# A change to a kernel

A Trainium2 kernel in raw Bass. Each change is traced through the code before it is run; then its result is given, and at the end why.

## The inputs

From the reference program:

~~~python
kernel_name = 'mk_xattn_ffn_d2_seqx_r8_7a8386'
~~~

The reference program's inputs, by name, type and shape:

~~~text
x: float32 [8, 128, 128]
ctx_768: float32 [8, 128, 96]
L0_xattn_Wq: float32 [128, 512]
L0_xattn_Wk: float32 [96, 512]
L0_xattn_Wv: float32 [96, 512]
L0_xattn_Wo: float32 [512, 128]
L0_xattn_bo: float32 [128]
L0_ffn_Wg: float32 [128, 8]
L0_ffn_W1: float32 [8, 128, 256]
L0_ffn_W2: float32 [8, 128, 256]
L0_ffn_W3: float32 [8, 256, 128]
L1_xattn_Wq: float32 [128, 128]
L1_xattn_bq: float32 [128]
L1_xattn_Wk: float32 [96, 128]
L1_xattn_bk: float32 [128]
L1_xattn_Wv: float32 [96, 128]
L1_xattn_bv: float32 [128]
L1_xattn_Wo: float32 [128, 128]
L1_xattn_bo: float32 [128]
L1_ffn_k0: bool [256, 512]
L1_ffn_k1: bool [512, 512]
L1_ffn_k2: bool [512, 128]
L1_ffn_s0: float32 []
L1_ffn_s1: float32 []
L1_ffn_s2: float32 []
~~~

## The kernel

This version passes the check below. Parts that the changes do not touch are left out, as marked.

~~~python
from contextlib import ExitStack
import concourse.bass as bass
from concourse import mybir
F32 = mybir.dt.float32
F32R = mybir.dt.float32r
I32 = mybir.dt.int32
U32 = mybir.dt.uint32
U8 = mybir.dt.uint8
ALU = mybir.AluOpType
ACT = mybir.ActivationFunctionType
X = mybir.AxisListType.X
P = 128
NB = 8
NP = NB // 2
TG = 512
NT = NB * P // TG
C = 128
# ... lines 18 to 22 left out
E = 8
# ... lines 24 to 26 left out
NG = 4
# ... lines 28 to 33 left out
def program(nc, a, out):
    with ExitStack() as ctx:
        def sb(name, shape, dt=F32):
            return ctx.enter_context(nc.sbuf_tensor(name, shape, dt))
        def sem(name):
            return ctx.enter_context(nc.semaphore(name))
        x_sb = sb("x_sb", [P, NB, C])
# ... lines 41 to 44 left out
        warm = sb("warm", [P, 1])
        ctxT = sb("ctxT", [CK1, NB * P])
        ctxT_hi = sb("ctxT_hi", [CK1, NB * P], F32R)
        ctxT_lo = sb("ctxT_lo", [CK1, NB * P], F32R)
        stats = sb("stats", [P, NB, 6])
        meanvar = sb("meanvar", [P, NB, 2])
        ve = sb("ve", [P, NB])
# ... lines 52 to 57 stand in the diff
        w_raw = sb("w_raw", [P, 2, I0])
        wq0, wk0, w12 = w_raw[:, 0, :], w_raw[0:CK, 1, :], w_raw
        wq0_hi = sb("wq0_hi", [C, I0], F32R)
        wq0_lo = sb("wq0_lo", [C, I0], F32R)
        wk0_hi = sb("wk0_hi", [CK1, I0], F32R)
        wk0_lo = sb("wk0_lo", [CK1, I0], F32R)
        wv0 = sb("wv0", [CK, I0])
# ... lines 65 to 77 left out
        wg = sb("wg", [C, E])
        wg_hi = sb("wg_hi", [C, E], F32R)
        wg_lo = sb("wg_lo", [C, E], F32R)
        lg = sb("lg", [P, NB, E])
# ... lines 82 to 84 left out
        iota_e = sb("iota_e", [P, NB, E])
# ... lines 86 to 89 left out
        pick = sb("pick", [P, 2, NB, E])
        picked = sb("picked", [P, 2, NB, E])
        comb = sb("comb", [P, E, NB])
# ... lines 93 to 106 left out
        ones_r = sb("ones_r", [2, TG], F32R)
# ... lines 108 to 112 left out
        part = sb("part", [P, 2, TG], F32R)
        k_st = sb("k_st", [P, NG, NB * P], F32R)
        k_bd = sb("k_bd", [P, 2, NG, 4, P], F32R)
        q_st = sb("q_st", [P, 2, NG, P], F32R)
# ... lines 117 to 128 left out
        scale = sb("scale", [P, 3])
        scale2 = sb("scale2", [P, 3])
        h_c = sb("h_c", [P, 2, F1 // P, TG], F32R)
# ... lines 132 to 134 left out
        lgT = kT0[0:E, 3, :]
# ... lines 136 to 138 left out
        q_all = h_c[:, :, :, :].rearrange("p s k n -> p (s k n)").rearrange("p (g n) -> p g n", g=NG)
# ... lines 140 to 148 left out
        ps = ctx.enter_context(nc.psum_tensor("ps", [P, 8, 512], F32))
        M0 = 6
        NK1 = 2 * NP
        LN_BANK = ((M0, 5), (4, M0 + 1), (3, M0 + 1), (0, M0 + 1))
        ld_x, ld_ctx, ld_v0, ld_w0, ld_w1, ld_d = (sem(n) for n in ("ld_x", "ld_ctx", "ld_v0", "ld_w0", "ld_w1", "ld_d"))
        ld_up = [sem("ld_up0"), sem("ld_up1")]
        ld_down = [sem("ld_down0"), sem("ld_down1")]
        stored = sem("stored")
        const_ok, zeros_ok, split_w0, split_w1, masks = (sem(n) for n in (
            "const_ok", "zeros_ok", "split_w0", "split_w1", "masks"))
# ... lines 159 to 166 stand in the diff
                                    "oT_ps", "oT", "wo", "x"))
        g_T, g_lT, g_ps, g_lg, g_top, g_idx, g_f, g_d, g_e, g_s, g_w, g_pick, g_sel, g_ok = (
            sem("g_" + n) for n in ("T", "lT", "ps", "lg", "top", "idx", "f", "d", "e", "s", "w", "pick", "sel", "ok"))
        b_hi, b_lo, b_h, b_g, b_silu, b_u, b_y, b_acc = (
            sem("b_" + n) for n in ("hi", "lo", "h", "g", "silu", "u", "y", "acc"))
        k1_ps, k1_part, k1_st, v1_ps, v1_ok = (sem(n) for n in ("k1_ps", "k1_part", "k1_st", "v1_ps", "v1_ok"))
        c_q_ps, c_part, c_q, c_k, c_qs, c_v, c_s, c_max, c_sub, c_exp, c_pt_ps, c_pt, c_o, c_ov, c_ovT, c_rs, c_norm, \
            c_oT_ps, c_oT, c_wo, c_x = (
                sem("c_" + n) for n in ("q_ps", "part", "q", "k", "qs", "v", "s", "max", "sub", "exp", "pt_ps", "pt", "o",
                                        "ov", "ovT", "rs", "norm", "oT_ps", "oT", "wo", "x"))
        d_w, d_ps, d_relu_a, d_relu_v, d_yT, d_hi, d_lo, d_lo_p, d_y, d_yT_ps, d_x = (
            sem("d_" + n) for n in ("w", "ps", "relu_a", "relu_v", "yT", "hi", "lo", "lo_p", "y", "yT_ps", "x"))
# ... lines 179 to 185 left out
        def diagonal(j, half, column):
            flat = v_bd[j].rearrange("p h c -> p (h c)")
            first = half * 8 * P + column
            return bass.AP(tensor=flat.tensor, offset=flat.offset + first, ap=[flat.ap[0], [P + 8, 8], [1, 8]])
        block = ctx.enter_context(nc.Block())
        @block.sync
        def _(sp):
            sp.dma_start(ctx_sb[:, :, :], A["ctx_768"].rearrange("b t c -> t b c")).then_inc(ld_ctx, 16)
            sp.dma_start(wv0[:, :], A["L0_xattn_Wv"]).then_inc(ld_v0, 16)
            sp.dma_start(x_sb[:, :, :], A["x"].rearrange("b t c -> t b c")).then_inc(ld_x, 16)
# ... lines 196 to 204 left out
            for dst, src in ((k0_i[:, :, :], A["L1_ffn_k0"].rearrange("(k p) c -> p k c", p=P)),
                             (k1_i[:, :, :], A["L1_ffn_k1"].rearrange("(k p) c -> p k c", p=P)),
                             (k2_i[:, :, :], A["L1_ffn_k2"].rearrange("(k p) c -> p k c", p=P)),
                             (scale[:, 0:1], row(A["L1_ffn_s0"], P)), (scale[:, 1:2], row(A["L1_ffn_s1"], P)),
                             (scale[:, 2:3], row(A["L1_ffn_s2"], P))):
# ... lines 210 to 219 left out
            with sp.Fori(1, E // 2) as i:
# ... lines 221 to 231 left out
        def _(pool):
            step = [0]
            def chain(ins):
                step[0] += 1
                ins.then_inc(pool_step, 1)
                pool.wait_ge(pool_step, step[0])
            def ln_root(s, t):
                pool.wait_ge(ln_seed, s)
                bs = slice(4 * t, 4 * t + 4)
                v, y, h, z = ve[:, bs], rs[:, bs], nt[:, bs], nu[:, bs]
                chain(pool.tensor_tensor(h, y, y, ALU.mult))
                chain(pool.tensor_tensor(h, h, v, ALU.mult))
                chain(pool.tensor_scalar(z, h, -10.0 / 3, None, ALU.add))
                chain(pool.tensor_tensor(z, z, h, ALU.mult))
                chain(pool.tensor_scalar(z, z, 5.0, None, ALU.add))
                chain(pool.tensor_tensor(y, z, y, ALU.mult))
                chain(pool.tensor_tensor(h, y, y, ALU.mult))
                chain(pool.tensor_tensor(h, h, v, ALU.mult))
                chain(pool.tensor_scalar(h, h, -0.5 * 0.375 ** 3, 1.5 * 0.375, ALU.mult, ALU.add))
                pool.tensor_tensor(y, h, y, ALU.mult).then_inc(ln_rs, 1)
            def ln_scale(s, t):
                pool.wait_ge(ln_rs, s)
                for b in range(4 * t, 4 * t + 4):
                    pool.tensor_scalar(xn[:, b, :], x_sb[:, b, :], meanvar[:, b, 0:1], rs[:, b:b + 1],
                                       ALU.subtract, ALU.mult).then_inc(ln_xn, 1)
            pool.memset(ones[:, :], 1.0).then_inc(const_ok, 1)
            chain(pool.memset(ident[:, :], 0.0))
            chain(pool.memset(zero[:, :], 0.0))
# ... lines 260 to 265 left out
            chain(pool.iota(iota_e[:, :, :], [[0, NB], [1, E]], base=0, channel_multiplier=0,
# ... lines 267 to 269 left out
            for w, hi, lo in ((wk0, wk0_hi, wk0_lo), (wq0, wq0_hi, wq0_lo)):
                rows = w.shape[0]
                chain(pool.tensor_copy(hi[0:rows, :], w))
                pool.tensor_tensor(lo[0:rows, :], w, f32(hi[0:rows, :]), ALU.subtract).then_inc(split_w0, 1)
            pool.wait_ge(ld_x, 16)
            for b in range(NB):
                pool.wait_ge(ln_xn, b + 1)
                pool.tensor_tensor(x_sb[:, b, :], x_sb[:, b, :], bo0[:, :], ALU.add).then_inc(xb0, 1)
            pool.wait_ge(ld_w1, 16 * 8)
            def split_repeated(w, hi, lo):
                chain(pool.tensor_copy(stacked(hi), repeated(w)))
                pool.tensor_tensor(stacked(lo), repeated(w), stacked(f32(hi)), ALU.subtract).then_inc(split_w1, 1)
            pool.wait_ge(k0_ps, NC0 * NT)
            split_repeated(wk1, wk1_hi, wk1_lo)
            pool.memset(f32(ones_r[:, :]), 1.0).then_inc(split_w1, 1)
            chain(pool.memset(block_of[:, :], 1.0))
            chain(pool.affine_select(out=block_of[:, :], in_=block_of[:, :], compare_op=ALU.is_ge, fill=0.0, base=0,
                                     pattern=[[-32, 4]], channel_multiplier=1))
            chain(pool.affine_select(out=block_of[:, :], in_=block_of[:, :], compare_op=ALU.is_ge, fill=0.0, base=31,
                                     pattern=[[32, 4]], channel_multiplier=-1))
            def split_expert(e, buf):
                pool.wait_ge(ld_up[buf], (e - buf) * 16 + 32)
                if not isinstance(e, int) or e >= 2:
# ... lines 293 to 300 left out
            pool.tensor_scalar(d1_w[:, :, :], k1_u[:, :, :], 2.0, -1.0, ALU.mult, ALU.add).then_inc(d_w, 1)
            pool.tensor_scalar(d2_w[:, :, :], k2_u[:, :, :], 2.0, -1.0, ALU.mult, ALU.add).then_inc(d_w, 1)
            pool.wait_ge(a_q_ps, 2 * NP)
# ... lines 304 to 312 left out
            with pool.Fori(1, E // 2) as i:
                for buf in range(2):
                    split_expert(i * 2 + buf, buf)
            def stage_k(b, j):
                keys = f32(k_st[:, :, bass.ds(b * P, P)]).unsqueeze(2).to_broadcast([P, NG, 4, P])
                blocks = block_of[:, :].unsqueeze(1).unsqueeze(3).to_broadcast([P, NG, 4, P])
                pool.tensor_tensor(k_bd[:, j, :, :, :], keys, blocks, ALU.mult).then_inc(c_k, 1)
# ... lines 320 to 324 left out
                    pool.tensor_copy(diagonal(j, half, 0), src).then_inc(c_v, 1)
            pool.wait_ge(zeros_ok, 7)
            pool.wait_ge(v1_ok, NT)
            pool.wait_ge(k1_st, 2)
            for j in range(2):
                stage_k(j, j)
                stage_v(j, j)
# ... lines 332 to 338 stand in the diff
                pool.wait_ge(c_s, p * 8 - 4)
                pool.wait_ge(k1_st, NK1)
                stage_k(p * 2, 0)
                pool.wait_ge(c_q, NG * NT)
                stage_q(p * 2, 0)
                pool.wait_ge(c_o, p * 8 - 4)
                stage_v(p * 2, 0)
# ... lines 346 to 351 left out
            ln_scale(3, 0)
# ... lines 353 to 359 left out
        def _(pe):
            def split3(dst, w_hi, w_lo, x_hi, x_lo, start=True, stop=True):
                pe.matmul(dst, w_hi, x_hi, start=start, stop=False)
                pe.matmul(dst, w_hi, x_lo, start=False, stop=False)
                return pe.matmul(dst, w_lo, x_hi, start=False, stop=stop)
            def ln_transposes(s, t):
                for k in range(4):
                    pe.wait_ge(ln_xn, NB * s + 4 * t + k + 1)
                    ins = pe.transpose(ps[:, LN_BANK[s][t], k * P:(k + 1) * P], xn[:, 4 * t + k, :], ident[:, :])
                ins.then_inc(ln_ps, 1)
# ... lines 370 to 385 left out
            def k0_keys(t, k, bank):
                sl = slice(t * TG, (t + 1) * TG)
                split3(ps[:, bank, :], wk0_hi[0:CK, k * P:(k + 1) * P], wk0_lo[0:CK, k * P:(k + 1) * P],
# ... lines 389 to 399 left out
            def a_queries(p):
                for m in range(2):
                    for k in (2 * m, 2 * m + 1):
                        ins = split3(ps[:, M0 + m, (k % 2) * 2 * P:(k % 2 + 1) * 2 * P],
# ... lines 404 to 406 left out
            def a_scores(p, j):
                for h in range(H0):
                    if isinstance(p, int) and p == 0 and j == 0 and h % 4 == 0:
# ... lines 410 to 415 left out
            def a_probs_turn(p, j):
# ... lines 417 to 419 left out
                elif isinstance(p, int) and p == 0:
# ... lines 421 to 433 left out
            def a_out_turn(p, j):
                if isinstance(p, int) and p == NP - 1:
                    pe.wait_ge(v1_ok, 1)
                pe.wait_ge(a_norm, p * 2 + j + 1)
                for k in range(NC0):
                    ins = pe.transpose(ps[:, M0 + j, k * P:(k + 1) * P], o_sb[:, j, k * P:(k + 1) * P], ident[:, :])
                ins.then_inc(a_oT_ps, 1)
            def a_out(p, j):
                pe.wait_ge(a_oT, p * 2 + j + 1)
                for k in range(NC0):
                    ins = pe.matmul(ps[:, M0 + j, 0:C], oT[:, j, k * P:(k + 1) * P], wo0[:, k, :],
                                    start=(k == 0), stop=(k == NC0 - 1))
                ins.then_inc(a_wo, 1)
            def a_step(p, first, last):
                a_probs_turn(p, 0)
                if not last:
                    if first:
# ... lines 451 to 454 left out
                else:
                    pe.wait_ge(a_x, p * 2)
                    for b in range(NB):
                        ins = pe.matmul(ps[:, M0 if b < 4 else 1, (b % 4) * C:(b % 4 + 1) * C],
# ... lines 459 to 477 left out
            pe.wait_ge(ln_lo, 1)
            pe.wait_ge(ln_hi, 1)
# ... lines 480 to 485 left out
            pe.wait_ge(ln_lo, NT)
            pe.wait_ge(ln_hi, NT)
# ... lines 488 to 490 left out
            k0_keys(1, 2, M0)
            k0_keys(1, 3, M0 + 1)
            pe.wait_ge(v0_ok, NB)
            a_step(0, True, False)
            with pe.Fori(1, NP - 1) as p:
                a_step(p, False, False)
            a_step(NP - 1, False, True)
            def k1_keys(i, m):
                for k in range(2):
                    gs, cols = slice((2 * m + k) * P, (2 * m + k + 1) * P), bass.ds(i * 2 * P, 2 * P)
                    ins = split3(ps[:, M0 + m, k * 2 * P:(k + 1) * 2 * P], wk1_hi[:, gs], wk1_lo[:, gs],
                                 ctxT_hi[:, cols], ctxT_lo[:, cols])
# ... lines 503 to 509 stand in the diff
                    v = q * NH + c
                    if not (isinstance(q, int) and q == 0):
                        pe.wait_ge(b_u, v - 1)
                    sl = slice(t * TG, (t + 1) * TG)
                    for half, bank, s in ((0, c, b_h), (HID, 2 + c, b_g)):
                        w = slice(half + c * P, half + (c + 1) * P)
                        split3(ps[:, bank, :], w12_hi[:, buf, w], w12_lo[:, buf, w],
# ... lines 517 to 521 left out
                    for c in range(NH):
                        ins = pe.matmul(ps[:, 4 + slot, k * C:(k + 1) * C], uT[:, slot, c, k * P:(k + 1) * P],
                                        w3[:, buf, c, :], start=(c == 0), stop=(c == NH - 1))
                ins.then_inc(b_y, 1)
            pe.wait_ge(ln_lo, 2 + 1)
            pe.wait_ge(b_lo, 1)
            pe.wait_ge(v1_ok, NT)
# ... lines 529 to 534 stand in the diff
            pe.wait_ge(g_lT, NT)
            for b in range(NB):
# ... lines 537 to 545 stand in the diff
                b_down(i * 4 + 1, 1, 0, i)
                b_hidden(i * 4 + 3, 1, 1)
                k1_keys(i, 1)
                b_down(i * 4 + 2, 0, 1, i)
                pe.wait_ge(b_lo, i * 2 + 3)
# ... lines 551 to 567 stand in the diff
                pe.wait_ge(ln_lo, 2 * NT + t + 1)
                pe.wait_ge(ln_hi, 2 * NT + t + 1)
                if n > NG:
                    pe.wait_ge(c_q, n)
                gs, sl = slice(g * P, (g + 1) * P), slice(t * TG, (t + 1) * TG)
                split3(ps[:, bank, :], wq1_hi[:, gs], wq1_lo[:, gs], xT_hi[:, sl], xT_lo[:, sl], stop=False)
                pe.matmul(ps[:, bank, :], bq1_s[:, gs], ones_r[:, :], start=False, stop=True).then_inc(c_q_ps, 1)
            def c_scores(p, u):
# ... lines 576 to 579 left out
                if isinstance(n, int) and n < 8:
# ... lines 581 to 587 left out
                if not (isinstance(p, int) and n < 4):
# ... lines 589 to 591 left out
            def c_turn(p, u):
                pe.wait_ge(c_exp, p * 8 + (u + 1))
                for h in range(4):
                    ins = pe.transpose(ps[:, 4 + u % 2, h * P:(h + 1) * P], sh1[:, u % 4, h * P:(h + 1) * P], ident[:, :])
                ins.then_inc(c_pt_ps, 1)
            def c_values(p, u, first):
                j, half = u // 4, u % 4 // 2
                pe.wait_ge(c_pt, p * 8 + (u + 1))
                if u % 4 == 0:
                    pe.wait_ge(c_v, p * 4 + (2 * j + 2))
                    if not (first and isinstance(p, int)):
                        pe.wait_ge(c_x, p * 2 + (j - 1))
                    elif j == 1:
                        pe.wait_ge(c_q, NG * NT)
                for h in range(4):
                    hh = 4 * (u % 4) + h
                    ins = pe.matmul(ps[:, M0 + j, half * P:(half + 1) * P], v_bd[j][:, hh, :],
                                    sh1T[:, u % 4, h * P:(h + 1) * P], start=(hh % 8 == 0), stop=(hh % 8 == 7))
                ins.then_inc(c_o, 1)
            def c_tail(b, j, stage):
                if stage == 0:
                    pe.wait_ge(c_ov, b + 1)
                    for half in range(2):
                        ins = pe.transpose(ps[:, M0 + j, (2 + half) * P:(3 + half) * P], ov[:, half * P:(half + 1) * P],
                                           ident[:, :])
                    ins.then_inc(c_ovT, 1)
                elif stage == 1:
                    pe.wait_ge(c_norm, b + 1)
                    pe.transpose(ps[:, M0 + j, 0:P], o1[:, :], ident[:, :]).then_inc(c_oT_ps, 1)
                else:
                    pe.wait_ge(c_oT, b + 1)
                    pe.matmul(ps[:, M0 + j, P:P + C], o1T[:, :], wo1[:, :], start=True, stop=True).then_inc(c_wo, 1)
            def d_unit(n):
                layer, t, m = D_ORDER[n]
                sl, ms = slice(t * TG, (t + 1) * TG), slice(m * P, (m + 1) * P)
                if n == 0:
                    pe.wait_ge(d_w, 3)
                if layer == 0:
                    pe.wait_ge(ln_lo, 3 * NT + t + 1)
                    pe.wait_ge(ln_hi, 3 * NT + t + 1)
# ... lines 632 to 636 left out
                if n >= 4:
                    pe.wait_ge(d_relu_a if n % 2 == 0 else d_relu_v, (n - 4) // 2 + 1)
                for i, (w_, x_) in enumerate(terms):
                    if layer > 0 and i % 2 == 0:
                        made = D_ORDER.index((layer - 1, t, i // 2))
                        pe.wait_ge(d_lo_p if made in (0, 2) else d_lo, made // 2 + 1 if made < 4 else made - 1)
                    ins = pe.matmul(ps[:, (n + 1) % 4, :], w_, x_, start=(i == 0), stop=(i == len(terms) - 1))
# ... lines 644 to 656 stand in the diff
                        c_tail(p * 2, 0, u - 4)
                    if last and u == 4:
                        ln_transposes(3, 0)
                    if last and u >= 6:
                        d_unit(2 * u - 12)
                        d_unit(2 * u - 11)
            pe.wait_ge(masks, 12)
            for n in range(NG):
# ... lines 665 to 672 stand in the diff
            c_step(NP - 1, False, True)
            c_tail(NB - 1, 1, 0)
            c_tail(NB - 1, 1, 1)
            c_tail(NB - 1, 1, 2)
            for n in range(4, len(D_ORDER)):
                if n == 6:
                    ln_transposes(3, 1)
# ... lines 680 to 686 left out
        def _(act):
            def table(function):
                act.activation(warm[:, :], zero[:, :], function)
            def ln_hi_copy(s, t):
                act.wait_ge(ln_ps, NT * s + t + 1)
                sl = slice(t * TG, (t + 1) * TG)
                act.activation(xT_hi[:, sl], ps[:, LN_BANK[s][t], :], ACT.Copy).then_inc(ln_hi, 1)
            for t in range(NT):
                act.wait_ge(ctxT_ps, t + 1)
                act.activation(ctxT[0:CK, t * TG:(t + 1) * TG], ps[0:CK, t, :], ACT.Copy).then_inc(ctxT_f, 1)
            act.wait_ge(const_ok, 3)
            act.wait_ge(ctxT_f, NT)
            for b in range(NB):
                act.wait_ge(v0_ps, b + 1)
                act.activation(v0[:, b, :], ps[:, 4 + b % 2, :], ACT.Copy).then_inc(v0_ok, 1)
                if b < NT:
                    sl = slice(b * TG, (b + 1) * TG)
                    act.activation(ctxT_hi[:, sl], ctxT[:, sl], ACT.Copy).then_inc(ctxT_h, 1)
            ln_hi_copy(0, 0)
            for k in (0, 2):
                act.wait_ge(k0_ps, k + 1)
                act.activation(kT0[:, k, 0:TG], ps[:, k, :], ACT.Copy).then_inc(k0_ok_a, 1)
            ln_hi_copy(0, 1)
            def a_query_copy(n):
                act.wait_ge(zeros_ok, 1)
                for m in range(2):
                    act.wait_ge(a_q_ps, n + m + 1)
                    act.activation(q_od[64:P, 2 * m:2 * m + 2, :],
                                   ps[64:P, M0 + m, :].rearrange("p (k t) -> p k t", k=2), ACT.Copy,
                                   scale=D0 ** -0.5).then_inc(a_qo, 1)
            def a_exp_heads(p, j):
                act.wait_ge(a_max, p * 2 + j + 1)
                for h in range(H0):
                    ins = act.activation(probs[:, j, h, :], ps[:, 2 * j + h // 4, (h % 4) * P:(h % 4 + 1) * P], ACT.Exp,
                                         bias=negmax[:, j, h:h + 1], scale=1.0, accum_out=sums[:, j, h:h + 1])
                ins.then_inc(a_exp, 1)
            def a_oT_copy(p, j):
                act.wait_ge(a_oT_ps, p * 2 + j + 1)
                act.activation(oT[:, j, :], ps[:, M0 + j, :], ACT.Copy).then_inc(a_oT, 1)
            def a_step(p, last):
# ... lines 727 to 730 left out
                act.activation(probsT[:, 1, 4:8, :].rearrange("p h k -> p (h k)"), ps[:, 5, :], ACT.Copy).then_inc(a_pt_a, 1)
                if last:
                    for k in range(NT):
# ... lines 734 to 736 left out
                        act.activation(v1[:, 4 * k:4 * k + 4, :], ps[:, 1 if k else M0, :].rearrange("p (b c) -> p b c", c=C),
                                       ACT.Copy).then_inc(v1_ok, 1)
                a_oT_copy(p, 0)
                a_oT_copy(p, 1)
                if last:
                    ln_hi_copy(1, 0)
# ... lines 743 to 746 left out
            with act.Fori(0, NP - 1) as p:
                a_step(p, False)
            a_step(NP - 1, True)
            table(ACT.Silu)
            def b_silu_step(q):
                for c in range(NH):
                    v = q * NH + c
                    act.wait_ge(b_h, v + 1)
                    if not (isinstance(q, int) and q == 0):
# ... lines 756 to 799 stand in the diff
            def c_turn_copy(p, u):
                act.wait_ge(c_pt_ps, p * 8 + (u + 1))
                act.activation(sh1T[:, u % 4, :], ps[:, 4 + u % 2, :], ACT.Copy).then_inc(c_pt, 1)
            def c_tail(b, j, stage):
                if stage == 0:
                    act.wait_ge(c_o, b * 4 + 4)
                    act.activation(ov[:, :], ps[:, M0 + j, 0:2 * P], ACT.Copy).then_inc(c_ov, 1)
                elif stage == 2:
                    act.wait_ge(c_oT_ps, b + 1)
                    act.activation(o1T[:, :], ps[:, M0 + j, 0:P], ACT.Copy).then_inc(c_oT, 1)
            def c_step(p, first, last):
                for u in range(8):
                    if u < 3 and not first:
# ... lines 813 to 824 stand in the diff
                layer, t, m = D_ORDER[n]
                act.wait_ge(d_ps, n + 1)
                if n == 0:
                    act.wait_ge(masks, 3)
                act.activation(h_at[layer, t][:, 0, m, :], ps[:, (n + 1) % 4, :], ACT.Relu,
                               scale=scale2[:, layer:layer + 1]).then_inc(d_hi, 1)
                if n % 2 == 0:
                    if n >= 8:
                        act.wait_ge(d_lo, n - 5)
# ... lines 834 to 841 stand in the diff
            c_step(NP - 1, False, True)
            d_evacuate(0)
            c_tail(NB - 1, 1, 0)
            d_evacuate(1)
            c_tail(NB - 1, 1, 2)
            for n in range(2, 16):
                if n == 5:
                    ln_hi_copy(3, 1)
                d_evacuate(n)
            for t in range(NT):
                act.wait_ge(d_ps, 16 + t + 1)
                act.activation(yT[:, t, :], ps[:, 1 + t, :], ACT.Copy, scale=scale[:, 2:3]).then_inc(d_yT, 1)
        @block.vector
        def _(dve):
            nwt = [0]
            def ln_stats(b):
                dve.bn_stats(stats[:, b:b + 1, :].rearrange("p o s -> p (o s)") if isinstance(b, int) else
                             stats[:, bass.ds(b, 1), :].rearrange("p o s -> p (o s)"),
                             x_sb[:, b, :] if isinstance(b, int) else
                             x_sb[:, bass.ds(b, 1), :].rearrange("p o c -> p (o c)")).then_inc(ln_st, 1)
            def newton(ins):
                nwt[0] += 1
                ins.then_inc(ln_nw, 1)
                dve.wait_ge(ln_nw, nwt[0])
            def ln_moments(s, t):
                for b in range(4 * t, 4 * t + 4):
                    dve.wait_ge(ln_st, NB * s + b + 1)
                    dve.bn_aggr(meanvar[:, b, :], stats[:, b, :]).then_inc(ln_mv, 1)
            def ln_guess(s, t):
                bs = slice(4 * t, 4 * t + 4)
                ln_moments(s, t)
                dve.wait_ge(ln_mv, NB * s + 4 * t + 4)
                newton(dve.tensor_scalar(ve[:, bs], meanvar[:, bs, 1], EPS, None, ALU.add))
                newton(dve.tensor_scalar(nt[:, bs].bitcast(I32), ve[:, bs].bitcast(I32), 1, None, ALU.logical_shift_right))
                ins = dve.tensor_scalar(rs[:, bs].bitcast(I32), nt[:, bs].bitcast(I32), -1.0, float(RSQRT_SEED), ALU.mult, ALU.add)
                return ins
            def ln_seed_pool(s, t):
                ln_guess(s, t).then_inc(ln_seed, 1)
            def ln_root(s, t):
                bs = slice(4 * t, 4 * t + 4)
                newton(ln_guess(s, t))
                newton(dve.tensor_tensor(nt[:, bs], rs[:, bs], rs[:, bs], ALU.mult))
                newton(dve.tensor_tensor(nu[:, bs], nt[:, bs], ve[:, bs], ALU.mult))
                newton(dve.scalar_tensor_tensor(nt[:, bs], nu[:, bs], -10.0 / 3, nu[:, bs], ALU.add, ALU.mult))
                newton(dve.scalar_tensor_tensor(rs[:, bs], nt[:, bs], 5.0, rs[:, bs], ALU.add, ALU.mult))
                newton(dve.tensor_tensor(nt[:, bs], rs[:, bs], rs[:, bs], ALU.mult))
                newton(dve.scalar_tensor_tensor(nu[:, bs], nt[:, bs], -0.5 * 0.375 ** 3, ve[:, bs], ALU.mult, ALU.mult))
                newton(dve.scalar_tensor_tensor(rs[:, bs], nu[:, bs], 1.5 * 0.375, rs[:, bs], ALU.add, ALU.mult))
            def ln_scale(t):
                for b in range(4 * t, 4 * t + 4):
                    dve.tensor_scalar(xn[:, b, :], x_sb[:, b, :], meanvar[:, b, 0:1], rs[:, b:b + 1],
                                      ALU.subtract, ALU.mult).then_inc(ln_xn, 1)
            def ln_low(s, t):
                dve.wait_ge(ln_hi, NT * s + t + 1)
                sl = slice(t * TG, (t + 1) * TG)
                dve.tensor_tensor(xT_lo[:, sl], ps[:, LN_BANK[s][t], :], f32(xT_hi[:, sl]), ALU.subtract).then_inc(ln_lo, 1)
# ... lines 898 to 901 left out
            ln_scale(0)
            for t in range(NT):
                dve.wait_ge(ctxT_h, t + 1)
                sl = slice(t * TG, (t + 1) * TG)
                dve.tensor_tensor(ctxT_lo[:, sl], ctxT[:, sl], f32(ctxT_hi[:, sl]), ALU.subtract).then_inc(ctxT_ok, 1)
            ln_root(0, 1)
            ln_scale(1)
            def k0_copy(t, k, bank):
                dve.wait_ge(k0_ps, NC0 * t + k + 1)
                dve.tensor_copy(kT0[:, k, t * TG:(t + 1) * TG], ps[:, bank, :]).then_inc(k0_ok_v, 1)
            ln_low(0, 0)
            k0_copy(0, 1, 1)
            k0_copy(0, 3, 3)
            def small_weights():
                dve.wait_ge(ld_d, 16 * 6)
                dve.tensor_tensor(d0_w[:, :], k0_u[:, 0, :], k0_u[:, 1, :], ALU.subtract).then_inc(d_w, 1)
                dve.tensor_scalar(scale2[:, :], scale[:, :], 2.0, None, ALU.mult).then_inc(masks, 1)
                dve.wait_ge(masks, 1)
                dve.tensor_scalar(scale2[:, 0:1], scale2[:, 0:1], 2.0, None, ALU.mult).then_inc(masks, 1)
                dve.wait_ge(ld_w0, 16 * 5)
                dve.tensor_copy(wg_hi[:, :], wg[:, :]).then_inc(masks, 1)
                dve.wait_ge(masks, 3)
                dve.tensor_tensor(wg_lo[:, :], wg[:, :], f32(wg_hi[:, :]), ALU.subtract).then_inc(masks, 1)
            def stack_masks():
                dve.wait_ge(const_ok, 4)
                dve.tensor_scalar(bit_i[:, 0:1], row_i[:, :], 4, 1, ALU.logical_shift_right, ALU.bitwise_and).then_inc(masks, 1)
                dve.tensor_scalar(bit_i[:, 1:2], row_i[:, :], 3, 1, ALU.logical_shift_right, ALU.bitwise_and).then_inc(masks, 1)
                dve.tensor_scalar(bit_i[:, 2:3], row_i[:, :], 0, 1, ALU.logical_shift_right, ALU.bitwise_and).then_inc(masks, 1)
                dve.wait_ge(masks, 7)
                dve.tensor_copy(is_lo[:, :], bit_i[:, :]).then_inc(masks, 1)
                dve.wait_ge(masks, 8)
                dve.tensor_scalar(sign[:, :], is_lo[:, :], -2.0, 1.0, ALU.mult, ALU.add).then_inc(masks, 1)
                dve.wait_ge(masks, 9)
                dve.wait_ge(ld_w1, 16 * 8)
                dve.tensor_scalar(bq1_r[:, :], bq1[:, :], sign[0:2, 2:3], None, ALU.mult).then_inc(masks, 1)
                dve.wait_ge(masks, 10)
                dve.scalar_tensor_tensor(bq1_p[:, :], bq1[:, :], is_lo[0:2, 2:3], f32(bq1_r[:, :]), ALU.mult, ALU.add).then_inc(masks, 1)
                dve.wait_ge(masks, 11)
                dve.tensor_copy(stacked(bq1_s), repeated(bq1_p)).then_inc(masks, 1)
            def a_query_copy(n):
                for m in range(2):
                    dve.wait_ge(a_q_ps, n + m + 1)
                    dve.tensor_scalar(q_ev[0:64, 2 * m:2 * m + 2, :],
                                      ps[0:64, M0 + m, :].rearrange("p (k t) -> p k t", k=2), D0 ** -0.5, None,
                                      ALU.mult).then_inc(a_qe, 1)
# ... lines 947 to 955 left out
            def a_normalise(p, j):
# ... lines 957 to 960 left out
                dve.tensor_tensor(o_sb[:, j, :].rearrange("p (h d) -> p h d", d=D0),
                                  ps[:, 2 * j, :].rearrange("p (h d) -> p h d", d=D0),
                                  rsum[:, j, :].unsqueeze(2).to_broadcast([P, H0, D0]), ALU.mult).then_inc(a_norm, 1)
            def a_residual(p, j):
                dve.wait_ge(a_wo, p * 2 + j + 1)
                xs = x_sb[:, bass.ds(p * 2 + j, 1), :].rearrange("p o c -> p (o c)")
                dve.tensor_tensor(xs, ps[:, M0 + j, 0:C], xs, ALU.add).then_inc(a_x, 1)
            def a_step(p, first, last):
                a_probsT_copy(p, 0)
                if first:
# ... lines 971 to 985 left out
                else:
                    dve.wait_ge(ln_rs, 1)
                    ln_scale(0)
                a_residual(p, 0)
                if last:
                    ln_low(1, 0)
                a_residual(p, 1)
            a_query_copy(0)
            ln_low(0, 1)
# ... lines 995 to 999 left out
            k0_copy(1, 2, M0)
            k0_copy(1, 3, M0 + 1)
            dve.wait_ge(xb0, NB)
            a_step(0, True, False)
            with dve.Fori(1, NP - 1) as p:
                a_step(p, False, False)
            a_step(NP - 1, False, True)
# ... lines 1007 to 1010 left out
            ln_scale(1)
            ln_low(1, 1)
            def b_gate(q, slot):
                for c in range(NH):
# ... lines 1015 to 1017 left out
                    dve.tensor_tensor(uT[:, slot, c, :], ps[:, 2 + c, :], silu[:, c, :], ALU.mult).then_inc(b_u, 1)
            def b_add(q, slot, e, t, before):
                dve.wait_ge(b_y, q + 1)
                dve.wait_ge(b_acc, before)
                for k in range(4):
                    b = 4 * t + k
                    ins = dve.scalar_tensor_tensor(x_sb[:, b, :], ps[:, 4 + slot, k * C:(k + 1) * C],
                                                   comb[:, bass.ds(e, 1), b:b + 1].rearrange("p o b -> p (o b)"),
# ... lines 1026 to 1037 stand in the diff
            for b in range(NB):
                dve.max(top[:, b, :], lg[:, b, :]).then_inc(g_top, 1)
            for b in range(NB):
                dve.wait_ge(g_top, b + 1)
                dve.max_index(topi[:, b, :], top[:, b, :], lg[:, b, :]).then_inc(g_idx, 1)
            dve.wait_ge(g_top, NB)
            dve.tensor_tensor(gd[:, :], top[:, :, 1], top[:, :, 0], ALU.subtract).then_inc(g_d, 1)
            dve.wait_ge(g_idx, NB)
# ... lines 1046 to 1048 left out
            dve.tensor_scalar(gw[:, 0, :], gw[:, 1, :], -1.0, 1.0, ALU.mult, ALU.add).then_inc(g_w, 1)
            dve.wait_ge(g_f, 1)
            dve.wait_ge(g_w, 2)
            for k in range(2):
                dve.tensor_tensor(pick[:, k, :, :], iota_e[:, :, :], topf[:, :, k:k + 1].to_broadcast([P, NB, E]),
                                  ALU.is_equal).then_inc(g_pick, 1)
            for k in range(2):
                dve.wait_ge(g_pick, k + 1)
                dve.tensor_tensor(picked[:, k, :, :], pick[:, k, :, :], gw[:, k, :].unsqueeze(2).to_broadcast([P, NB, E]),
                                  ALU.mult).then_inc(g_sel, 1)
            dve.wait_ge(g_sel, 2)
            for t in range(NT):
                bs = slice(4 * t, 4 * t + 4)
                dve.tensor_tensor(comb[:, :, bs].rearrange("p e b -> p b e"), picked[:, 0, bs, :], picked[:, 1, bs, :],
# ... lines 1063 to 1069 stand in the diff
                b_gate(q + 3, 1)
                k1_stack(i, 1)
                b_add(q + 2, 0, e + 1, 0, q + 3)
# ... lines 1073 to 1080 stand in the diff
            b_add(q + 2, 0, E - 1, 0, q + 3)
            dve.wait_ge(b_acc, q + 5)
            for b in range(4):
                ln_stats(b)
            b_gate(q + 3, 1)
            ln_root(2, 0)
# ... lines 1087 to 1093 stand in the diff
            def c_query_stack(n):
                g, t = n % NG, n // NG
                dve.wait_ge(c_part, n + 1)
                dve.scalar_tensor_tensor(q_all[:, g, t * TG:(t + 1) * TG], ps[:, g if t == 0 else M0 + 1, :],
                                         is_lo[:, 0:1], f32(part[:, n % 2, :]), ALU.mult, ALU.add).then_inc(c_q, 1)
            ln_seed_pool(2, 1)
            for n in range(NG):
                c_query_stack(n)
            def c_shift(p, u):
# ... lines 1103 to 1106 left out
                if not (isinstance(p, int) and n < 4):
# ... lines 1108 to 1111 left out
            def c_tail(b, j, stage):
                if stage == 1:
                    dve.wait_ge(c_ovT, b + 1)
                    o = ps[:, M0 + j, 2 * P:4 * P].rearrange("p (a s h d) -> p a s h d", a=2, s=2, d=D1)
                    dve.reciprocal(rsum1[:, :].rearrange("p (a h) -> p a h", a=2), o[:, :, 1, :, 0]).then_inc(c_rs, 1)
                    dve.wait_ge(c_rs, b + 1)
                    dve.tensor_tensor(o1[:, :].rearrange("p (a h d) -> p a h d", a=2, d=D1), o[:, :, 0, :, :],
                                      rsum1[:, :].rearrange("p (a h) -> p a h", a=2).unsqueeze(3)
                                      .to_broadcast([P, 2, 8, D1]), ALU.mult).then_inc(c_norm, 1)
                elif stage == 3:
                    dve.wait_ge(c_wo, b + 1)
                    xs = x_sb[:, bass.ds(b, 1), :].rearrange("p o c -> p (o c)")
                    dve.tensor_tensor(xs, ps[:, M0 + j, P:P + C], xs, ALU.add).then_inc(c_x, 1)
                    dve.wait_ge(c_x, b + 1)
                    ln_stats(b)
            def c_step(p, first, last):
# ... lines 1128 to 1147 stand in the diff
                c_step(p, False, False)
            c_step(NP - 1, False, True)
            def d_whole(n):
                dve.wait_ge(d_hi, n + 1)
                if n >= 8:
                    dve.wait_ge(d_lo, n - 5)
                layer = D_ORDER[n][0]
                dve.tensor_scalar(relu[:, n % 4, :], ps[:, (n + 1) % 4, :], scale2[:, layer:layer + 1], 0.0,
                                  ALU.mult, ALU.max).then_inc(d_relu_v, 1)
# ... lines 1157 to 1169 left out
            ln_scale(1)
            for n in range(4, 16):
                if n == 5:
                    ln_low(3, 1)
# ... lines 1174 to 1176 left out
            for t in range(NT):
                dve.wait_ge(d_yT_ps, t + 1)
                dve.tensor_tensor(fin[:, t, :], ps[:, 4 + t, :],
                                  x_sb[:, 4 * t:4 * t + 4, :].rearrange("p b c -> p (b c)"), ALU.add).then_inc(d_x, 1)
# ... lines 1181 to 1203 left out
~~~

## The check

Each version is built for the chip and then run in the instruction-level simulator with its race detector on. The run must end, and the outputs must be finite and agree with the reference within bounds. A version can fail by a data race, a semaphore race, a deadlock, NaN or inf, wrong values, a read of memory that it has not written, or a refusal by the build. The simulator fills memory that was never written with NaN and refuses most reads of bytes that still belong to an earlier tile. The race detector takes semaphore waits and drains, with what follows from them, as order. Queue order serves between TensorE's matmuls and transposes, except in the row-tile case below; on another engine it does not order a compute instruction's write after an earlier compute instruction's read, whatever the distance. It also counts as data races, when nothing orders them, two engines on one PSUM bank and 32-partition quadrant, reads included; two matmuls from different row tiles of one tiling mode into one bank and quadrant; and two Pool instructions in which different Q7 cores both read or both write the same 16 partitions, the cores being counted from each operand's start partition. A wait on an engine's compute instruction covers its earlier compute instructions. Most reads of SBUF or PSUM bytes last written under another tensor's name are refused, padding included.

## Change 1, to the kernel above

~~~diff
--- before.py
+++ after.py
@@ -52,6 +52,7 @@
         rs = sb("rs", [P, NB])
         nt = sb("nt", [P, NB])
         nu = sb("nu", [P, NB])
+        nm = sb("nm", [P, NB])
         xn = sb("xn", [P, NB, C])
         xT_hi = sb("xT_hi", [P, NB * P], F32R)
         xT_lo = sb("xT_lo", [P, NB * P], F32R)
@@ -159,8 +160,8 @@
         pool_step = sem("pool_step")
         ctxT_ps, ctxT_f, ctxT_h, ctxT_ok = (sem(n) for n in ("ctxT_ps", "ctxT_f", "ctxT_h", "ctxT_ok"))
         k0_ps, k0_ok_a, k0_ok_v, v0_ps, v0_ok = (sem(n) for n in ("k0_ps", "k0_ok_a", "k0_ok_v", "v0_ps", "v0_ok"))
-        ln_st, ln_mv, ln_nw, ln_seed, ln_rs, ln_xn, ln_ps, ln_hi, ln_lo = (sem(n) for n in (
-            "ln_st", "ln_mv", "ln_nw", "ln_seed", "ln_rs", "ln_xn", "ln_ps", "ln_hi", "ln_lo"))
+        ln_st, ln_mv, ln_nw, ln_seed, ln_rs, ln_nm, ln_xn, ln_ps, ln_hi, ln_lo = (sem(n) for n in (
+            "ln_st", "ln_mv", "ln_nw", "ln_seed", "ln_rs", "ln_nm", "ln_xn", "ln_ps", "ln_hi", "ln_lo"))
         xb0, xb1 = sem("xb0"), sem("xb1")
         a_q_ps, a_qe, a_qo, a_s, a_max, a_exp, a_pt_ps, a_pt_v, a_pt_a, a_o, a_rs, a_norm, a_oT_ps, a_oT, a_wo, a_x = (
             sem("a_" + n) for n in ("q_ps", "qe", "qo", "s", "max", "exp", "pt_ps", "pt_v", "pt_a", "o", "rs", "norm",
@@ -332,7 +333,9 @@
             for b in range(NB):
                 if b == 4:
                     ln_root(2, 1)
-                    ln_scale(2, 1)
+                    pool.wait_ge(ln_rs, 2)
+                    chain(pool.tensor_tensor(nm[:, 4:NB], meanvar[:, 4:NB, 0], rs[:, 4:NB], ALU.mult))
+                    pool.tensor_scalar(nm[:, 4:NB], nm[:, 4:NB], -1.0, None, ALU.mult).then_inc(ln_nm, 1)
                 pool.wait_ge(ln_xn, 2 * NB + b + 1)
                 pool.tensor_tensor(x_sb[:, b, :], x_sb[:, b, :], bo1[:, :], ALU.add).then_inc(xb1, 1)
             with pool.Fori(1, NP) as p:
@@ -503,7 +506,7 @@
                 ins.then_inc(k1_ps, 1)
             pe.wait_ge(masks, 12)
             def gate_logits(t):
-                split3(ps[0:E, M0 if t == 0 else 4, :], wg_hi[:, :], wg_lo[:, :],
+                split3(ps[0:E, 5 - t, :], wg_hi[:, :], wg_lo[:, :],
                        xT_hi[:, t * TG:(t + 1) * TG], xT_lo[:, t * TG:(t + 1) * TG]).then_inc(g_T, 1)
             def b_hidden(q, buf, t, chunks=range(NH)):
                 for c in chunks:
@@ -529,6 +532,8 @@
             b_hidden(0, 0, 0)
             gate_logits(0)
             ln_transposes(1, 1)
+            pe.wait_ge(split_w1, 3)
+            k1_keys(0, 0)
             pe.wait_ge(ln_lo, 2 * NT)
             gate_logits(1)
             b_hidden(1, 0, 1, (0,))
@@ -537,9 +542,7 @@
                 ins = pe.transpose(ps[:, 5, b * E:(b + 1) * E], lgT[:, b * P:(b + 1) * P], ident[0:E, 0:E])
             ins.then_inc(g_ps, 1)
             b_hidden(1, 0, 1, (1,))
-            pe.wait_ge(split_w1, 3)
             with pe.Fori(0, NP - 1) as i:
-                k1_keys(i, 0)
                 b_down(i * 4, 0, 0, i)
                 pe.wait_ge(b_lo, i * 2 + 2)
                 b_hidden(i * 4 + 2, 1, 0)
@@ -551,17 +554,17 @@
                 b_hidden(i * 4 + 4, 0, 0)
                 b_down(i * 4 + 3, 1, 1, i)
                 b_hidden(i * 4 + 5, 0, 1)
+                k1_keys(i + 1, 0)
             q = 2 * E - 4
-            k1_keys(NP - 1, 1)
             b_down(q, 0, 0, NP - 1)
             pe.wait_ge(b_lo, E)
             b_hidden(q + 2, 1, 0)
             b_down(q + 1, 1, 0, NP - 1)
             b_down(q + 2, 0, 1, NP - 1)
             b_hidden(q + 3, 1, 1)
-            k1_keys(NP - 1, 0)
             b_down(q + 3, 1, 1, NP - 1)
             ln_transposes(2, 0)
+            k1_keys(NP - 1, 1)
             def c_queries(n):
                 g, t = n % NG, n // NG
                 bank = g if t == 0 else M0 + 1
@@ -644,13 +647,15 @@
                 ins.then_inc(d_ps, 1)
             def c_step(p, first, last):
                 for u in range(8):
-                    if first and u < 4:
+                    if first and 2 <= u < 4:
                         c_queries(NG + u)
                     if not (last and u + 3 >= 8):
                         c_scores(p, u + 3)
                     if not (last and u == 7):
                         c_turn(p, u + 1)
                     c_values(p, u, first)
+                    if first and u < 2:
+                        c_queries(NG + u)
                     if u < 3 and not first:
                         c_tail(p * 2 - 1, 1, u)
                     if 4 <= u < 7:
@@ -665,8 +670,9 @@
                 c_queries(n)
             for u in range(3):
                 c_scores(0, u)
+            c_turn(0, 0)
+            pe.wait_ge(k1_st, NK1)
             ln_transposes(2, 1)
-            c_turn(0, 0)
             c_step(0, True, False)
             with pe.Fori(1, NP - 1) as p:
                 c_step(p, False, False)
@@ -756,44 +762,47 @@
                         act.wait_ge(b_u, v - 1)
                     act.activation(silu[:, c, :], ps[:, c, :], ACT.Silu).then_inc(b_silu, 1)
             def k1_signed(i, m):
-                act.wait_ge(k1_ps, i * 2 + (m + 1) if not isinstance(i, int) else NK1 - m)
+                act.wait_ge(k1_ps, i * 2 + (m + 1))
                 act.activation(part[:, m, :], ps[:, M0 + m, :], ACT.Copy, scale=sign[:, 1:2]).then_inc(k1_part, 1)
             def gate_copy(t):
                 act.wait_ge(g_T, t + 1)
-                act.activation(lgT[:, t * TG:(t + 1) * TG], ps[0:E, M0 if t == 0 else 4, :], ACT.Copy).then_inc(g_lT, 1)
+                act.activation(lgT[:, t * TG:(t + 1) * TG], ps[0:E, 5 - t, :], ACT.Copy).then_inc(g_lT, 1)
             b_silu_step(0)
             ln_hi_copy(1, 1)
             gate_copy(0)
+            act.wait_ge(masks, 12)
+            k1_signed(0, 0)
             gate_copy(1)
             b_silu_step(1)
             act.wait_ge(g_d, 1)
             act.activation(gw[:, 1, :], gd[:, :], ACT.Sigmoid).then_inc(g_w, 1)
             table(ACT.Silu)
-            act.wait_ge(masks, 12)
             with act.Fori(0, NP - 1) as i:
-                k1_signed(i, 0)
                 b_silu_step(i * 4 + 2)
                 b_silu_step(i * 4 + 3)
                 k1_signed(i, 1)
                 b_silu_step(i * 4 + 4)
                 b_silu_step(i * 4 + 5)
-            k1_signed(NP - 1, 1)
+                k1_signed(i + 1, 0)
             b_silu_step(2 * E - 2)
             b_silu_step(2 * E - 1)
             table(ACT.Exp)
-            k1_signed(NP - 1, 0)
             def c_query_signed(n):
                 act.wait_ge(c_q_ps, n + 1)
                 if n >= 2:
                     act.wait_ge(c_q, n - 1)
                 else:
-                    act.wait_ge(k1_st, NK1 - n)
+                    act.wait_ge(k1_st, NK1 - 1 + n)
                 act.activation(part[:, n % 2, :], ps[:, n if n < NG else M0 + 1, :], ACT.Copy,
                                scale=sign[:, 0:1]).then_inc(c_part, 1)
             ln_hi_copy(2, 0)
+            k1_signed(NP - 1, 1)
             for n in range(NG):
                 c_query_signed(n)
-            ln_hi_copy(2, 1)
+            act.wait_ge(ln_nm, 1)
+            for b in range(4, NB):
+                act.activation(xn[:, b, :], x_sb[:, b, :], ACT.Identity, bias=nm[:, b:b + 1],
+                               scale=rs[:, b:b + 1]).then_inc(ln_xn, 1)
             def c_exp_unit(p, u):
                 act.wait_ge(c_sub, p * 8 + (u + 1))
                 act.activation(sh1[:, u % 4, :], sh1[:, u % 4, :], ACT.Exp, scale=D1 ** -0.5).then_inc(c_exp, 1)
@@ -813,12 +822,14 @@
                         c_tail(p * 2 - 1, 1, u)
                     if 4 <= u < 7:
                         c_tail(p * 2, 0, u - 4)
-                    if first and u < 4:
+                    if first and 2 <= u < 4:
                         c_query_signed(NG + u)
                     if not (last and u + 2 >= 8):
                         c_exp_unit(p, u + 2)
                     if not (last and u == 7):
                         c_turn_copy(p, u + 1)
+                    if first and u < 2:
+                        c_query_signed(NG + u)
                     if last and u == 4:
                         ln_hi_copy(3, 0)
             def d_evacuate(n):
@@ -834,8 +845,9 @@
                     act.activation(relu[:, n % 4, :], ps[:, (n + 1) % 4, :], ACT.Relu,
                                    scale=scale2[:, layer:layer + 1]).then_inc(d_relu_a, 1)
             c_exp_unit(0, 0)
+            c_turn_copy(0, 0)
+            ln_hi_copy(2, 1)
             c_exp_unit(0, 1)
-            c_turn_copy(0, 0)
             c_step(0, True, False)
             with act.Fori(1, NP - 1) as p:
                 c_step(p, False, False)
@@ -1026,12 +1038,13 @@
                                                    x_sb[:, b, :], ALU.mult, ALU.add)
                 ins.then_inc(b_acc, 1)
             def k1_stack(i, m):
-                dve.wait_ge(k1_part, i * 2 + (m + 1) if not isinstance(i, int) else NK1 - m)
+                dve.wait_ge(k1_part, i * 2 + (m + 1))
                 dve.scalar_tensor_tensor(k_st[:, 2 * m:2 * m + 2, bass.ds(i * 2 * P, 2 * P)],
                                          ps[:, M0 + m, :].rearrange("p (g n) -> p g n", g=2), is_lo[:, 1:2],
                                          f32(part[:, m, :]).rearrange("p (g n) -> p g n", g=2),
                                          ALU.mult, ALU.add).then_inc(k1_st, 1)
             b_gate(0, 0)
+            k1_stack(0, 0)
             dve.wait_ge(g_ps, 1)
             dve.tensor_copy(lg[:, :, :].rearrange("p b e -> p (b e)"), ps[:, 5, 0:NB * E]).then_inc(g_lg, 1)
             dve.wait_ge(g_lg, 1)
@@ -1063,7 +1076,6 @@
                                   ALU.add).then_inc(b_acc, 1)
             with dve.Fori(0, NP - 1) as i:
                 q, e = i * 4, i * 2
-                k1_stack(i, 0)
                 b_add(q, 0, e, 0, q + 1)
                 b_gate(q + 2, 0)
                 b_add(q + 1, 1, e, 1, q + 2)
@@ -1073,8 +1085,8 @@
                 b_gate(q + 4, 0)
                 b_add(q + 3, 1, e + 1, 1, q + 4)
                 b_gate(q + 5, 1)
+                k1_stack(i + 1, 0)
             q = 2 * E - 4
-            k1_stack(NP - 1, 1)
             b_add(q, 0, E - 2, 0, q + 1)
             b_gate(q + 2, 0)
             b_add(q + 1, 1, E - 2, 1, q + 2)
@@ -1087,7 +1099,7 @@
             ln_scale(0)
             b_add(q + 3, 1, E - 1, 1, q + 4)
             ln_low(2, 0)
-            k1_stack(NP - 1, 0)
+            k1_stack(NP - 1, 1)
             dve.wait_ge(b_acc, q + 6)
             for b in range(4, NB):
                 ln_stats(b)
@@ -1128,20 +1140,22 @@
                 for u in range(8):
                     if u < 4 and not first:
                         c_tail(p * 2 - 1, 1, u)
-                    if first and u < 4:
+                    if first and 2 <= u < 4:
                         c_query_stack(NG + u)
                     if u >= 4:
                         c_tail(p * 2, 0, u - 4)
                     if not (last and u + 3 >= 8):
                         c_shift(p, u + 3)
+                    if first and u < 2:
+                        c_query_stack(NG + u)
                     if last and u == 0:
                         ln_seed_pool(3, 0)
                     if last and u == 4:
                         ln_low(3, 0)
             c_shift(0, 0)
-            ln_low(2, 1)
             c_shift(0, 1)
             c_shift(0, 2)
+            ln_low(2, 1)
             dve.wait_ge(xb1, NB)
             c_step(0, True, False)
             with dve.Fori(1, NP - 1) as p:
~~~

### Trace

1. Hunks in order.
 - `nm` [P, NB] is new, and so is the semaphore `ln_nm`.
 - Pool replaces `ln_scale(2, 1)` by a wait on `ln_rs` 2 and two ops writing `nm[:, 4:NB]`.
 - `gate_logits`/`gate_copy` use bank `5 - t` (was M0, 4).
 - PE, ACT and DVE move `k1` (0, 0) before the expert loop, (i+1, 0) to its end, and (NP-1, 1) last; the waits lose their special case.
 - `c_query_signed` waits for `k1_st` NK1-1+n.
 - ACT writes `xn[:, 4..7]` with `Identity`.
 - `ln_transposes(2, 1)`, `ln_hi_copy(2, 1)` and `ln_low(2, 1)` move later, and `c_queries` 4 and 5 follow `c_values` 0 and 1, with matching ACT and DVE moves.

2. `nm` bytes. `ln_rs` is 1 from the first Pool root (DVE waits for 1 before `ln_scale(0)`) and 2 from `ln_root(2, 1)`, so `pool.wait_ge(ln_rs, 2)` orders the `rs` read after its write. `meanvar[:, 4:NB, 0]` was written by DVE before the `ln_seed` increment that `ln_root` awaited. The product goes through `chain`, so the in-place multiply by -1 has a semaphore in between. Both are SBUF operands, legal for Pool. Columns 4..7 are exactly those read. Growth is 32 bytes.

3. ACT's new `xn` write: `act.activation(xn[:, b, :], x_sb[:, b, :], ACT.Identity, bias=nm..., scale=rs...)`. The Trainium skill's ScalarE page gives func(scale*in + bias), with per-partition [128,1] operands allowed, and says cheap functions such as identity sit in every table set. The result rs*x - mean*rs is the same normalisation.
 Does `x_sb` get changed under it? Pool's bo1 add waits for `ln_xn` 2*NB+b+1, which ACT increments after its read. DVE's `b_add` writes precede `ln_stats`, `ln_seed`, `ln_rs` and `ln_nm`. Old readers of `xn[:, 4..7]`, the transposes (1, 1), were awaited through `ln_ps` in `ln_hi_copy(1, 1)`. Each access is ordered.

4. Can different engines' increments meet one `ln_xn` wait? DVE gives 17..20; Pool awaits 17..20 before it computes `nm`; ACT gives 21..24 only after `ln_nm`. Pool's `ln_scale(3, 0)` comes after its wait for 24. The increments are serial.
 Later writes of `rs` and `meanvar` columns 4..7 on DVE follow `dve.wait_ge(xb1, NB)`, behind Pool's wait for 24.

5. Bank 5 for `gate_logits(0)`. The last ACT reader is the probsT copy from `ps[:, 5, :]`, ahead of the v1 copies, and PE waits `v1_ok` NT. DVE's attention reads precede `ln_low(1, 0)`, and PE waits `ln_lo` 3. `gate_logits(1)` keeps bank 4, whose LN readers those waits cover.
 The lgT transposes then write bank 5 after `pe.wait_ge(g_lT, NT)`, so `gate_copy(0)` has finished reading. The K=8 transposes and the K=128 matmuls share the bank, but that same wait separates them. `b_down` into bank 4 also comes after it.

6. Bank 6 for `k1_keys(0, 0)`. Previous readers are `a_oT_copy(NP-1, 0)`, the v1 copy and `a_residual(p, 0)`; `ln_low(1, 0)` follows that residual on DVE, so `ln_lo` 3 covers it. `wk1` is covered by `split_w1` 3, moved with the call. What the third increment needs is in left-out lines; two printed ones precede `a_q_ps`, and nothing printed ties the third to the gate. `sign` is covered by ACT's moved `masks` 12 wait. `is_lo` was awaited on DVE through `masks` 8.

7. Counts. PE issues (0,0)=1, then per trip (i,1)=2i+2 and (i+1,0)=2i+3: 2,3; 4,5; 6,7; then (3,1)=8. Waits i*2+m+1 give 1; 2,3; 4,5; 6,7; 8. They agree on ACT and DVE alike. `stage_k` for batches 0 and 1 waits `k1_st` 2, meaning (0,0) and (0,1): both pairs of head groups of columns 0..255. That is the needed set.

8. Reuse of bank 6 and `part[:, 0]` by (i+1, 0). `k1_keys` itself prints no wait. Before it, `b_hidden(4i+5)` chunk 1 waits `b_u` 2(4i+5)+1-1 = 8i+10, so `b_gate(4i+4)` is done. On DVE that follows `k1_stack(i, 0)` and (i, 1). For i=0 the value is 10, for i=2 it is 26. ACT's overwrite of `part` waits on that PE work, so it inherits the order. (i, 1) sits after `b_hidden(4i+3)`, `b_u` 8i+6, past `k1_stack(i-1, 1)`. The last, (3, 1), follows `b_hidden(15)`, `b_u` 30. The removed tail order leaves no gap here.

9. `c_query_signed(0)` writes `part[:, 0]` after `k1_st` 7, which is (3, 0); `c_query_signed(1)` after 8, which is (3, 1). The halves match the new order.

10. Startup for cycles. ACT: silu(0), hi copy, `gate_copy(0)`, `k1_signed(0,0)`, `gate_copy(1)`, silu(1). PE: hidden(0), gate 0, transposes, k1 keys, wait `ln_lo` 4, gate 1, hidden(1) chunk 0, wait `g_lT`. DVE has `ln_low(1, 1)` before `b_gate(0, 0)`, then `k1_stack(0,0)`, then `g_ps`. Nothing waits on a later item.

11. Bridge into `c_step`. PE: queries 0..3, scores 0..2, turn 0, `k1_st` 8, transposes (2,1), c_step. ACT: query copies, `ln_nm`, xn, exp 0, turn copy 0, hi copy (2,1), exp 1. DVE: seed, stacks 0..3, shifts 0..2, `ln_low(2,1)`, `xb1`.
 `ln_nm` needs DVE's `ln_scale(0)` and the seed, both before the stacks. Turn 0 needs exp 0, which needs shift 0. Transposes (2,1) need xn from ACT, issued before exp 0. Bank 7 was last read by `k1_stack(3, 1)`, which `k1_st` 8 closes.

12. c_step trips. u=0: PE scores 3, turn 1 (exp 1 issued), values 0 (`c_pt` 1), query 4 (`ln_lo` 6). ACT exp 2, turn copy 1, signed 4; DVE shift 3, stack 4. u=1: scores 4, turn 2, values 1, query 5 after `c_q` 5, from stack 4. u=2: query 6 waits `c_q` 6, from stack 5 behind shift 4; scores 4 was issued at u=1. u=3: query 7, turn 4 after exp 4 at ACT u=2. u=4: `c_values` waits `c_q` 8 before writing bank 7. Bank 7 thus passes LN, queries, values in order, without a cycle. The extra conditions in `c_scores` and `c_shift` are left out, but their unit order is unchanged.

13. Weighing. No fault is found. The riskiest new access is the unguarded `k1_keys(i + 1, 0)` into bank 6, closed by the `b_u` wait in `b_hidden`; next is ACT's `xn` write, closed by `ln_nm` and Pool's `ln_xn` waits. Residual doubt lies in hidden aliases and the third `split_w1` increment. The forecast is that the version should pass.

Verdict before the run: it passes the check (chance of passing: 86 in 100).

### Result

The version passed the check.

## Why change 1 passed

A near version deadlocked:

~~~text
DeadlockException: Deadlock detected!
simulate(): machine quiescent with 20 timeline(s) still parked — deadlock:
  core 0 I-117: parked on SemWait { wait: SyncWait { sync_type: semaphore, id: 212, ant_name: Some("d_x"), wait_mode: sem_ge_imm, wait_value: Some(1), wait_reg: None }, receive_overhead_ns: 0 }
  core 0 I-1326: parked on SemWait { wait: SyncWait { sync_type: semaphore, id: 190, ant_name: Some("c_exp"), wait_mode: sem_ge_imm, wait_value: Some(1), wait_reg: None }, receive_overhead_ns: 29 }
[cut]
~~~

From that version to this one:

~~~diff
--- before.py
+++ after.py
@@ -804,5 +804,4 @@
                 act.activation(xn[:, b, :], x_sb[:, b, :], ACT.Identity, bias=nm[:, b:b + 1],
                                scale=rs[:, b:b + 1]).then_inc(ln_xn, 1)
-            ln_hi_copy(2, 1)
             def c_exp_unit(p, u):
                 act.wait_ge(c_sub, p * 8 + (u + 1))
@@ -847,6 +846,7 @@
                                    scale=scale2[:, layer:layer + 1]).then_inc(d_relu_a, 1)
             c_exp_unit(0, 0)
+            c_turn_copy(0, 0)
+            ln_hi_copy(2, 1)
             c_exp_unit(0, 1)
-            c_turn_copy(0, 0)
             c_step(0, True, False)
             with act.Fori(1, NP - 1) as p:
~~~

The easiest place to break is the move of `ln_transposes(2, 1)` on PE to after `c_turn(0, 0)`. `c_turn` opens with `pe.wait_ge(c_exp, p * 8 + (u + 1))`, so it needs `c_exp` 1, which only ACT's `c_exp_unit(0, 0)` raises. `ln_hi_copy(2, 1)` waits for `ln_ps` NT*2+1+1 = 6, which those transposes raise.

The deciding rule comes from the code: on an in-order queue, an instruction whose wait depends on later work of the same queue never starts. The passing version keeps ACT's order as exp 0, `c_turn_copy(0, 0)`, then `ln_hi_copy(2, 1)`. Exp 0 needs only DVE's `c_shift(0, 0)`, so the turn, the transposes and the copy follow in sequence.

In the near version `ln_hi_copy(2, 1)` stands right after the `xn` writes, ahead of `c_exp_unit(0, 0)`. ACT then waits on `ln_ps` 6, PE on `c_exp` 1, and each needs the other. The message shows I-1326 parked on `c_exp` 1, likely PE's `c_turn(0, 0)`; I-117 on `d_x` is likely a store waiting downstream. The early copy was safe before the change because PE issued `ln_transposes(2, 1)` before `c_turn(0, 0)`.

On a chip. No chip run of this version is shown, and a pass in the simulator leaves that open.

The trace in hindsight. The forecast was right. Step 11 decided it: it lists ACT as "exp 0, turn copy 0, hi copy (2,1), exp 1" against PE's turn 0 then transposes, and this is the order that the near version lacks. Recounts hold: `ln_xn` 17..20 then 21..24, `k1_st` 1 to 8, `b_u` 8i+10 and 30, and `c_q` 5 for query 5. Step 6 left the third `split_w1` increment open, because its surroundings are left out, and step 12 left the extra conditions in `c_scores` and `c_shift` open. The pass settles both for the simulator, together with the doubt about hidden aliases in step 13.

To carry over. When a producer moves later on one engine's queue, past a wait on another engine, check that the consumer on that other engine moves behind the instruction which satisfies the wait.
